# A change to a kernel

A Trainium2 kernel in raw Bass. Each change is traced through the code before it is run; then its result is given, and at the end why.

## The inputs

From the reference program:

~~~python
kernel_name = 'mk_lm_tower_d1_tok_ids768_r4_bd8a55'
~~~

The reference program's inputs, by name, type and shape:

~~~text
x: int32 [16, 128]
itok_BS_0_15: int32 [16, 128]
itok_BS_0_3: int32 [16, 128]
itok_BS_0_9999: int32 [16, 128]
itok_BS_0_2047: int32 [16, 128]
fside_BS_age_tau: float32 [16, 128]
fside_BS_delays_tau: float32 [16, 128]
L0_tok_word_table: float32 [8000, 192]
L0_tok_modalities_table: float32 [16, 192]
L0_tok_seg_table: float32 [4, 192]
L0_tok_npi_table: float32 [2500, 192]
L0_tok_posi_table: float32 [512, 192]
L0_tok_age_w: float32 [1, 191]
L0_tok_age_b: float32 [191]
L0_tok_age_w0: float32 [1, 1]
L0_tok_age_b0: float32 [1]
L0_tok_delay_w: float32 [1, 191]
L0_tok_delay_b: float32 [191]
L0_tok_delay_w0: float32 [1, 1]
L0_tok_delay_b0: float32 [1]
L0_tok_ln_gamma: float32 [192]
L0_tok_ln_beta: float32 [192]
L0_attn_qkv_w: float32 [576, 192]
L0_attn_qkv_b: float32 [576]
L0_attn_proj_w: float32 [192, 192]
L0_attn_proj_b: float32 [192]
L0_attn_q_norm_w: float32 [16]
L0_attn_k_norm_w: float32 [16]
L0_ffn_ln_w: float32 [192]
L0_ffn_w_router: float32 [192, 16]
L0_ffn_wi: float32 [16, 192, 768]
L0_ffn_wo: float32 [16, 768, 192]
~~~

## The kernel

This version passes the check below. Parts that the changes do not touch are left out, as marked.

~~~python
from contextlib import ExitStack
import concourse.bass as bass
from concourse import mybir
F32 = mybir.dt.float32
BF16 = mybir.dt.bfloat16
I32 = mybir.dt.int32
U32 = mybir.dt.uint32
ALU = mybir.AluOpType
ACT = mybir.ActivationFunctionType
AX = mybir.AxisListType.X
P = 128
NSEQ = 16
D = 192
HALF = D // 2
HEADS = 12
HD = D // HEADS
GROUPS = 3
CHUNKS = HEADS // GROUPS
HPAD = 32
NE = 16
CAP = 64
FF = 768
FC = FF // P
SLOTS = NSEQ * CAP
SPLIT = SLOTS // P
NLISTS = NE * SPLIT
WCOL = 2 * FF + FC * D
GW = GROUPS * HPAD
MODAL_V, SEG_V, WORD_V, NPI_V, POS_V = 16, 4, 8000, 2500, 512
T2V = D - 1
NPAIR = NSEQ // 2
NBLK = (NSEQ * P - NE) // P + NE
ROW = 2 * D + 1
BIG = float(1 << 20)
RSQRT_BITS = 1597463007.0
ROUND = 12582912.0
TWO_PI = 6.283185307179586
TWO_PI_HI = 6.28125
TWO_PI_LO = TWO_PI - TWO_PI_HI
PI_BELOW = 3.1415925
LN_EPS, NORM_EPS, RMS_EPS = 1e-12, 1e-5, 1e-6
SHARED = 7048
ARENA_FIRST = 10
def tower_kernel(nc, t, out):
    assert NBLK == 31
    ctx = ExitStack()
    with ctx:
        def sb(name, shape, dt=F32):
            return ctx.enter_context(nc.sbuf_tensor(name, shape, dt))
        sems = {}
        def sem(name):
            if name not in sems:
                sems[name] = ctx.enter_context(nc.semaphore("s_" + name))
            return sems[name]
        weights = sb("weights", [P, NE * WCOL])
        w_by_expert = weights[:, :].rearrange("p (e c) -> p e c", e=NE)
        shared = sb("shared", [P, SHARED])
        def carver(ap, start, end):
            at = [start]
            def carve(cols):
                a = at[0]
                at[0] += cols
                assert at[0] <= end, (at[0], end)
                return ap[:, a:a + cols]
            return carve
        arena = carver(weights, ARENA_FIRST * WCOL, NE * WCOL)
        share_a = carver(shared, 0, SHARED)
        share_b = carver(shared, 0, SHARED)
        terms = [arena(6 * D) for _ in range(2)]
        turns = [arena(2 * D) for _ in range(2)]
        xn = [arena(D) for _ in range(2)]
        xT = [arena(2 * P) for _ in range(2)]
        squares = [arena(2 * D) for _ in range(2)]
        qk_pad = [arena(2 * HEADS * HPAD) for _ in range(2)]
        kT16 = [arena(CHUNKS * P // 2).bitcast(BF16) for _ in range(2)]
        qT16 = [arena(CHUNKS * P // 2).bitcast(BF16) for _ in range(2)]
        kT = [arena(CHUNKS * P) for _ in range(2)]
        qT = [arena(HEADS * P) for _ in range(2)]
        v_aug = [arena(HEADS * HPAD) for _ in range(2)]
        h_all = arena(NSEQ * D)
        oT = [arena(2 * P) for _ in range(2)]
        pvT = [arena(HEADS * HPAD), share_a(HEADS * HPAD)]
        nT = oT
        probsT = [share_a(HEADS * P) for _ in range(2)]
        row = [share_a(ROW) for _ in range(2)]
# ... lines 86 to 91 left out
        res = [share_b(D) for _ in range(2)]
        grow = [share_b(ROW) for _ in range(4)]
        gT = [share_b(2 * P) for _ in range(2)]
        wi_now = [share_b(2 * FF) for _ in range(2)]
        ident = sb("ident", [P, P])
        identb = sb("identb", [P, 3, P], BF16)
        guard16 = [sb(f"guard16{u}", [P, HEADS], BF16) for u in range(2)]
        guardT = [sb(f"guardT{u}", [HEADS, P], BF16) for u in range(2)]
        wrout = sb("wrout", [HALF, 2, NE])
        vectors = sb("vectors", [P, 7, D])
        t2v_w, t2v_b = vectors[:, 0:2, :], vectors[:, 2:4, :]
        gamma_bc, beta_bc, lnw_bc = (vectors[:, k, :] for k in (4, 5, 6))
        tau = sb("tau", [P, 2, NSEQ])
        ids = sb("ids", [P, NSEQ, 4], I32)
# ... lines 106 to 109 left out
        qk_scale = sb("qk_scale", [GW, 1])
# ... lines 111 to 132 left out
        psum = [ctx.enter_context(nc.psum_tensor(f"psum{u}", [P, 4, 512], F32)) for u in range(2)]
        psum_s = [psum[u][:, 0:3, :] for u in range(2)]
        psum_m = [psum[u][:, 3, :] for u in range(2)]
        def cols(tile, start, n):
            return tile[:, start:start + n]
        STATS, MV, RSTD1, MV2, RSTD2, MV3, RSTD3, SSQ, RSTDN = 0, 8, 10, 12, 14, 16, 18, 20, 22
        NMR1, NMR2, NMR3, STATS3, RSUM, TOP, NEGTOP, EXPS, ZSUM, ONEH, SCR = 24, 25, 26, 28, 72, 84, 92, 93, 109, 110, 126
        TOPF, PRIO, BASE, KEEP, DEST, SPLITNO = 144, 145, 146, 147, 148, 149
        pair_dram = nc.dram_tensor("pair_rows", [MODAL_V * SEG_V, D], F32).ap()
        rows = nc.dram_tensor("token_rows", [NSEQ * P, ROW], F32).ap()
        lists = nc.dram_tensor("expert_lists", [P * NLISTS, 1], F32).ap()
        def freed(eng, semaphore, value):
            if not isinstance(value, int) or value > 0:
                eng.wait_ge(semaphore, value)
        def seqs(i):
            return [(u, 2 * i + u) for u in range(2)]
        def phase_b(eng, blocks):
            both = (0, 1)
            blocks(0, 0, both, both)
            blocks(1, 2, both, both)
            with eng.Fori(1, NBLK // 4 - 1) as d:
                blocks(2 * d, 0, both, both)
                blocks(2 * d + 1, 2, both, both)
            blocks(NBLK // 2 - 3, 0, both, both)
            blocks(NBLK // 2 - 2, 2, both, (0,))
            blocks(NBLK // 2 - 1, 0, both, ())
            blocks(NBLK // 2, 2, (0,), ())
        def next_blocks(q):
            if isinstance(q, int) and q >= NBLK // 2 - 1:
                return (0,) if q == NBLK // 2 - 1 else ()
            return (0, 1)
        def further(i):
            return not isinstance(i, int) or i + 3 < NPAIR
        def phase_a(start, eng, back, route):
            start()
            back(0, True, True, False)
            with eng.Fori(1, NPAIR - 3) as i:
                back(i, True, True, True)
            back(NPAIR - 3, True, True, True)
            back(NPAIR - 2, True, False, True)
            back(NPAIR - 1, False, False, True)
            route(NPAIR - 1)
        assert ARENA_FIRST - 4 == NPAIR - 2
        EARLY = 4
        N_CONST = 6
        LG = 0
# ... lines 179 to 181 left out
            def load(name, dst, src):
                sp.dma_start(dst, src).then_inc(sem(name), 16)
# ... lines 184 to 198 left out
            def load_expert(e):
                sp.dma_start(w_by_expert[0:HALF, e, 0:2 * FF].rearrange("p (k f) -> p k f", k=2),
                             t["wi"][e].rearrange("(k p) f -> p k f", p=HALF)).then_inc(sem("weights"), 16)
                sp.dma_start(w_by_expert[:, e, 2 * FF:WCOL].rearrange("p (k f) -> p k f", k=FC),
                             t["wo"][e].rearrange("(k p) f -> p k f", p=P)).then_inc(sem("weights"), 16)
            def load_expert_at(e):
                at = e * WCOL
                sp.dma_start(weights[0:HALF, bass.ds(at, 2 * FF)].rearrange("p (k f) -> p k f", k=2),
                             t["wi"][bass.ds(e, 1), :, :].rearrange("o (k p) f -> p (o k) f", p=HALF)).then_inc(sem("weights"), 16)
                sp.dma_start(weights[:, bass.ds(at + 2 * FF, FC * D)].rearrange("p (k f) -> p k f", k=FC),
                             t["wo"][bass.ds(e, 1), :, :].rearrange("o (k p) f -> p (o k) f", p=P)).then_inc(sem("weights"), 16)
            def store_and_load(i, experts):
                for u, n in seqs(i):
                    sp.wait_ge(sem("out0"), n + 1)
                    sp.dma_start(out[bass.ds(n * P, P), :], x2[u]).then_inc(sem("out_plain"), 16)
                    sp.dma_start(rows[bass.ds(n * P, P), :], row[u]).then_inc(sem("out_plain"), 16)
                for e in experts:
                    load_expert_at(e)
# ... lines 217 to 237 left out
        def _(pool):
# ... lines 239 to 241 left out
            def arrived(name, value):
                if isinstance(value, int):
                    pool.wait_ge(sem(name), value)
                else:
                    pool.wait_ge(sem(name), turn[name])
                    pool.reg_add(turn[name], turn[name], 1)
            nc.gpsimd.memset(ident[:, :], 0.0).then_inc(sem("g"), 1)
            nc.gpsimd.memset(identb[:, :, :], 1.0).then_inc(sem("g"), 1)
            pool.wait_ge(sem("g"), 2)
            nc.gpsimd.affine_select(out=ident[:, :], in_=ident[:, :], compare_op=ALU.not_equal, fill=1.0,
# ... lines 252 to 254 left out
            nc.gpsimd.affine_select(out=identb[:, 0, :], in_=identb[:, 0, :], compare_op=ALU.is_ge, fill=0.0,
                                    base=0, pattern=[[1, P]], channel_multiplier=-1).then_inc(sem("ident"), 1)
            nc.gpsimd.memset(mhalf[:, :], -0.5).then_inc(sem("g"), 1)
            nc.gpsimd.iota(expert_iota[:, :], [[1, NE]], base=0, channel_multiplier=0,
                           allow_small_or_imprecise_dtypes=True).then_inc(sem("ident"), 1)
            nc.gpsimd.iota(token_iota[:, :], [[P, NSEQ]], base=0, channel_multiplier=1,
                           allow_small_or_imprecise_dtypes=True).then_inc(sem("ident"), 1)
            nc.gpsimd.iota(list_edge[:, :], [[P, SPLIT]], base=P, channel_multiplier=0,
                           allow_small_or_imprecise_dtypes=True).then_inc(sem("ident"), 1)
            nc.gpsimd.iota(blk_idx[:, :], [[1, NBLK]], base=0, channel_multiplier=0,
                           allow_small_or_imprecise_dtypes=True).then_inc(sem("ident"), 1)
            for u in range(2):
                nc.gpsimd.memset(qT[u][0:GW, :], 0.0).then_inc(sem("zeros"), 1)
            G = nc.gpsimd
            def gather_tables(i, u):
                n = 2 * i + u
                freed(pool, sem("summed"), 2 * i)
                G.tensor_copy(idx4[u][:, :], ids[:, bass.ds(n, 1), :].rearrange("p a k -> p (a k)")).then_inc(sem("idx4"), 1)
                arrived("idx4", n + 1)
                for k, table in enumerate((t["word_table"], t["npi_table"], t["posi_table"], pair_dram)):
                    if k == 3 and isinstance(i, int) and n == 0:
                        pool.wait_ge(sem("pair_stored"), 16)
                    G.indirect_dma_start(
                        out=terms[u][:, k * D:(k + 1) * D], out_offset=None, in_=table,
                        in_offset=bass.IndirectOffsetOnAxis(ap=idx4[u][:, k:k + 1], axis=0),
                    ).then_inc(sem(f"gathered{u}"), 16)
            def power(i, src, made, done):
                for u, n in seqs(i):
                    pool.wait_ge(sem(made), n + 1)
                    G.tensor_tensor(cols(small[u], src[1], 1), cols(small[u], src[0], 1), mhalf[:, :], ALU.pow).then_inc(sem(done), 1)
            def embed(i):
                power(i, (MV + 1, RSTD1), "var1", "rstd1")
            def scale_shift(i):
                for u, n in seqs(i):
                    h = h_all[:, bass.ds(n * D, D)]
                    pool.wait_ge(sem("ident"), 7)
                    pool.wait_ge(sem("ln1a"), n + 1)
                    G.tensor_tensor(h, h, gamma_bc, ALU.mult).then_inc(sem("ln1b"), 1)
                for u, n in seqs(i):
                    h = h_all[:, bass.ds(n * D, D)]
                    pool.wait_ge(sem("ident"), 7)
                    pool.wait_ge(sem("ln1b"), n + 1)
                    G.tensor_tensor(h, h, beta_bc, ALU.add).then_inc(sem("h"), 1)
            def unrouted(i, u):
                n = 2 * i + u
                arrived("rp", n + 1)
                G.tensor_scalar(x2[u], row[u][:, 0:D], row[u][:, 2 * D:2 * D + 1], None, ALU.mult).then_inc(sem("rp_n"), 1)
                pool.wait_ge(sem("rp_n"), n + 1)
                G.tensor_tensor(x2[u], x2[u], row[u][:, D:2 * D], ALU.add).then_inc(sem("out0"), 1)
            def enlist(i, u):
                arrived("dest", 2 * i + u + 1)
                G.indirect_dma_start(
                    out=lists, out_offset=bass.IndirectOffsetOnAxis(ap=slot_i[u][:, :], axis=0),
                    in_=tok_col[u][:, :], in_offset=None, bounds_check=P * NLISTS - 1, oob_is_err=False,
                ).then_inc(sem("listed"), 16)
            def start():
                for i in range(2):
                    for u in range(2):
                        gather_tables(i, u)
                    embed(i)
                    if i == 0:
                        pool.wait_ge(sem("vectors"), 32)
                    scale_shift(i)
                    power(i, (MV2 + 1, RSTD2), "var2", "rstd2")
                for u in range(2):
                    gather_tables(2, u)
                pool.wait_ge(sem("lists0"), 16)
            def route(i):
                unrouted(i, 0)
                enlist(i, 0)
                enlist(i, 1)
                unrouted(i, 1)
# ... lines 327 to 352 left out
            def gather_rows(q, k0, us):
                for u in us:
                    arrived("gidx", 2 * q + u + 1)
                    G.indirect_dma_start(
                        out=grow[k0 + u], out_offset=None, in_=rows,
                        in_offset=bass.IndirectOffsetOnAxis(ap=gidx[k0 + u][:, :], axis=0),
                    ).then_inc(sem(f"rows{k0 + u}"), 16)
            def blocks(q, k0, us, ahead):
                for u in us:
                    arrived("res", 2 * q + u + 1)
                    G.indirect_dma_start(
                        out=out, out_offset=bass.IndirectOffsetOnAxis(ap=oidx[u][:, :], axis=0),
                        in_=res[u], in_offset=None, bounds_check=NSEQ * P - 1, oob_is_err=False,
                    ).then_inc(sem(f"scattered{u}"), 16)
                gather_rows(q + 2, k0, ahead)
# ... lines 368 to 371 left out
        def _(act):
            S = nc.scalar
            def normalize(dst, src, u, rstd, nmr):
                return S.activation(dst, src, ACT.Identity, scale=cols(small[u], rstd, 1), bias=cols(small[u], nmr, 1))
            def sines(i):
                for u, n in seqs(i):
                    r = turns[u].rearrange("p (k d) -> p k d", k=2)
                    a = terms[u][:, 4 * D:6 * D].rearrange("p (k d) -> p k d", k=2)
                    act.wait_ge(sem("reduced"), n + 1)
                    S.activation(a[:, :, 0:T2V], r[:, :, 0:T2V], ACT.Sin).then_inc(sem("sin"), 1)
            def ln1(i):
                for u, n in seqs(i):
                    h = h_all[:, bass.ds(n * D, D)]
                    act.wait_ge(sem("nmr1"), n + 1)
                    normalize(h, h, u, RSTD1, NMR1).then_inc(sem("ln1a"), 1)
            def attn_in(i):
                for u, n in seqs(i):
                    act.wait_ge(sem("nmr2"), n + 1)
                    freed(act, sem("p_xT"), 2 * i)
                    normalize(xn[u], h_all[:, bass.ds(n * D, D)], u, RSTD2, NMR2).then_inc(sem("xn"), 1)
            def turn_x(i, u):
                act.wait_ge(sem("p_xT"), 2 * i + u + 1)
                S.copy(xT[u][0:HALF, :], psum_s[u][0:HALF, 2, 0:2 * P]).then_inc(sem("xT"), 1)
            def squared(i):
                for u, n in seqs(i):
                    act.wait_ge(sem("p_qkv"), n + 1)
                    freed(act, sem("ssqk0"), 2 * i)
                    S.activation(squares[u], psum_s[u][:, 0, 0:2 * D], ACT.Square).then_inc(sem("sq"), 1)
            def values(i, u):
                n = 2 * i + u
                act.wait_ge(sem("p_qkv"), n + 1)
                freed(act, sem("p_pv"), n - 1 if not isinstance(i, int) or i else 0)
                S.copy(v_aug[u].rearrange("p (h d) -> p h d", d=HPAD)[:, :, 0:HD],
                       psum_s[u][:, 1, 0:D].rearrange("p (h d) -> p h d", d=HD)).then_inc(sem("v"), 1)
            def copy_pv(i, u):
                act.wait_ge(sem("p_pv"), 2 * i + u + 1)
                S.copy(pvT[u], psum_m[u][:, 0:HEADS * HPAD]).then_inc(sem("pvT"), 1)
            def turn_16(i, u):
                n = 2 * i + u
                act.wait_ge(sem("p_kT"), n + 1)
                S.copy(kT16[u][0:GW, :], psum_s[u][0:GW, 2, :]).then_inc(sem("kT16"), 1)
                act.wait_ge(sem("p_qT0"), n + 1)
                S.activation(qT16[u][0:GW, :], psum_s[u][0:GW, 1, :], ACT.Copy, scale=qk_scale[0:GW, 0:1]).then_inc(sem("qT16"), 1)
            def turn_qk(i, u):
                S.copy(kT[u][0:GW, :], psum_s[u][0:GW, 2, :])
                for g in range(GROUPS):
                    r = slice(g * HPAD, (g + 1) * HPAD)
                    last = S.activation(qT[u][r, :].rearrange("p (c g t) -> p c g t", c=CHUNKS, g=GROUPS)[:, :, g, :],
                                        psum_s[u][r, 1, :].rearrange("p (c t) -> p c t", c=CHUNKS), ACT.Copy, scale=qk_scale[r, 0:1])
                last.then_inc(sem("qT"), 1)
            def turn_guard(i, u):
                act.wait_ge(sem("p_guardT"), 2 * i + u + 1)
                S.activation(guardT[u][:, :], psum_m[u][0:HEADS, 2 * P:3 * P], ACT.Copy, scale=-1.0).then_inc(sem("guardT"), 1)
            def turn_n(i, u):
                act.wait_ge(sem("p_nT"), 2 * i + u + 1)
                S.copy(nT[u][0:HALF, :], psum_m[u][0:HALF, 2 * P:4 * P]).then_inc(sem("nT"), 1)
            def exp_logits(i):
                for u, n in seqs(i):
                    act.wait_ge(sem("negtop"), n + 1)
                    act.wait_ge(sem("topi"), n + 1)
                    S.activation(cols(small[u], EXPS, NE), psum_m[u][:, LG:LG + NE], ACT.Exp,
                                 bias=cols(small[u], NEGTOP, 1), accum_out=cols(small[u], ZSUM, 1)).then_inc(sem("zsum"), 1)
            def exp_scores(i, u):
                act.wait_ge(sem("p_sT"), 2 * i + u + 1)
                S.activation(probsT[u], psum_s[u].rearrange("p b c -> p (b c)"), ACT.Exp).then_inc(sem("probs"), 1)
            def start():
                sines(0)
# ... lines 439 to 441 left out
                turn_x(0, 1)
                sines(1)
                squared(0)
                values(0, 0)
                values(0, 1)
                act.wait_ge(sem("qk_scale"), 1)
                act.wait_ge(sem("zeros"), 4)
                for u in range(2):
                    turn_16(0, u)
                    turn_qk(0, u)
                ln1(1)
                turn_guard(0, 0)
                sines(2)
            def route(i):
                turn_n(i, 0)
                turn_n(i, 1)
                exp_logits(i)
            def back(i, with_front, with_tok, with_route):
# ... lines 460 to 477 left out
                copy_pv(i, 0)
                if with_front:
                    values(i + 1, 0)
                copy_pv(i, 1)
                if with_front:
                    values(i + 1, 1)
                    turn_16(i + 1, 0)
                    turn_qk(i + 1, 0)
                for u, n in seqs(i):
                    act.wait_ge(sem("p_oT"), n + 1)
                    S.copy(oT[u][0:HALF, :], psum_m[u][0:HALF, 2 * P:4 * P]).then_inc(sem("oT"), 1)
                if with_front:
                    turn_16(i + 1, 1)
                    turn_qk(i + 1, 1)
                    turn_guard(i + 1, 0)
                for u, n in seqs(i):
                    act.wait_ge(sem("nmr3"), n + 1)
                    freed(act, sem("out_plain"), 64 * i)
                    normalize(x2[u], h1[u], u, RSTD3, NMR3).then_inc(sem("x2"), 1)
                for u, n in seqs(i):
                    act.wait_ge(sem("x2"), n + 1)
                    S.activation(o_sb[u], x2[u], ACT.Square, accum_out=cols(small[u], SSQ + 1, 1)).then_inc(sem("ssq"), 1)
                if further(i):
                    sines(i + 3)
            phase_a(start, act, back, route)
            def turn_rows(q, us, u):
                if u in us:
                    act.wait_ge(sem("b_gT"), 2 * q + u + 1)
                    S.copy(gT[u][0:HALF, :], psum[u][0:HALF, 2, 0:2 * P]).then_inc(sem("gT"), 1)
            def relu(q, u):
                act.wait_ge(sem("b_hid"), 2 * q + u + 1)
                freed(act, sem("b_y"), 2 * q + u - 1 if not isinstance(q, int) or q else 0)
                S.activation(hidT[u], psum[u][:, 0:2, :].rearrange("p b c -> p (b c)")[:, 0:FC * P], ACT.Relu).then_inc(sem("hidT"), 1)
            def blocks(q, k0, us, ahead):
                after = next_blocks(q)
                for u in us:
                    relu(q, u)
                for u in after:
                    turn_rows(q + 1, after, u)
            turn_rows(0, (0, 1), 0)
            turn_rows(0, (0, 1), 1)
            act.wait_ge(sem("planned"), 1)
            phase_b(act, blocks)
        @block.vector
        def _(dve):
            V = nc.vector
            logit_turn = dve.alloc_register("turn_logit")
            dve.reg_mov(logit_turn, 1)
            for u in range(2):
                for tile in (xT[u], oT[u]):
                    V.memset(tile[HALF:HALF + 1, :], 1.0).then_inc(sem("ones"), 1)
                V.memset(v_aug[u].rearrange("p (h d) -> p h d", d=HPAD)[:, :, HD:HD + 1], 1.0).then_inc(sem("ones"), 1)
                V.memset(v_aug[u].rearrange("p (h d) -> p h d", d=HPAD)[:, :, HD + 1:HPAD], 0.0).then_inc(sem("ones"), 1)
            V.memset(tokens[:, :], 0.0).then_inc(sem("zeroed"), 1)
            V.memset(total[:, :], 0.0).then_inc(sem("total"), 1)
# ... lines 533 to 539 left out
            for k, rows in tables:
                dve.wait_ge(sem("wrap"), len(tables) + k + 1)
                V.tensor_scalar(wrapped[:, k, :], wrapped[:, k, :], 0.0, float(rows - 1), ALU.max, ALU.min).then_inc(sem("wrap"), 1)
            dve.wait_ge(sem("wrap"), 3 * len(tables))
            V.tensor_copy(ids[:, :, 0:3], wrapped[:, 0:3, :].rearrange("p k n -> p n k")).then_inc(sem("ids"), 1)
            V.scalar_tensor_tensor(ids[:, :, 3], wrapped[:, 3, :], float(SEG_V), wrapped[:, 4, :], ALU.mult, ALU.add).then_inc(sem("ids"), 1)
            dve.wait_ge(sem("pair_parts"), 32)
            V.tensor_tensor(pair_table[:, 0:D], pair_table[:, 0:D], pair_table[:, D:2 * D], ALU.add).then_inc(sem("pair_sum"), 1)
            for u in range(2):
                V.memset(qk_pad[u], 0.0).then_inc(sem("zeros"), 1)
            dve.wait_ge(sem("vectors"), 32)
            dve.wait_ge(sem("ident"), 7)
            def reduce_args(i):
                a = [terms[u][:, 4 * D:6 * D].rearrange("p (k d) -> p k d", k=2) for u in range(2)]
                for u, n in seqs(i):
                    freed(dve, sem("summed"), 2 * i)
                    for k in range(2):
                        V.scalar_tensor_tensor(a[u][:, k, :], t2v_w[:, k, :], tau[:, k, bass.ds(n, 1)], t2v_b[:, k, :],
                                               ALU.mult, ALU.add).then_inc(sem("arg"), 1)
                r = [turns[u].rearrange("p (k d) -> p k d", k=2) for u in range(2)]
                for u, n in seqs(i):
                    dve.wait_ge(sem("arg"), 2 * n + 2)
                    freed(dve, sem("sin"), 2 * i)
                    V.tensor_scalar(r[u], a[u], 1.0 / TWO_PI, ROUND, ALU.mult, ALU.add).then_inc(sem("turn0"), 1)
                for u, n in seqs(i):
                    dve.wait_ge(sem("turn0"), n + 1)
                    V.tensor_scalar(r[u], r[u], ROUND, None, ALU.subtract).then_inc(sem("turn1"), 1)
            def reduce_args_on(i):
                a = [terms[u][:, 4 * D:6 * D].rearrange("p (k d) -> p k d", k=2) for u in range(2)]
                r = [turns[u].rearrange("p (k d) -> p k d", k=2) for u in range(2)]
                for u, n in seqs(i):
                    x = a[u][:, :, 0:T2V]
                    dve.wait_ge(sem("turn1"), n + 1)
                    V.scalar_tensor_tensor(x, r[u][:, :, 0:T2V], -TWO_PI_HI, x, ALU.mult, ALU.add).then_inc(sem("turn2"), 1)
                for u, n in seqs(i):
                    x, y = a[u][:, :, 0:T2V], r[u][:, :, 0:T2V]
                    dve.wait_ge(sem("turn2"), n + 1)
                    V.scalar_tensor_tensor(y, y, -TWO_PI_LO, x, ALU.mult, ALU.add).then_inc(sem("turn3"), 1)
                for u, n in seqs(i):
                    y = r[u][:, :, 0:T2V]
                    dve.wait_ge(sem("turn3"), n + 1)
                    V.tensor_scalar(y, y, PI_BELOW, -PI_BELOW, ALU.min, ALU.max).then_inc(sem("reduced"), 1)
            def variance(i, src, source, made, stats_at, mv_at, eps, tag):
                for u, n in seqs(i):
# ... lines 584 to 594 left out
            def shift(i, mv_at, rstd_at, nmr_at, tag):
                for u, n in seqs(i):
                    s = small[u]
                    dve.wait_ge(sem("rstd" + tag), n + 1)
                    V.scalar_tensor_tensor(cols(s, nmr_at, 1), cols(s, mv_at, 1), -1.0, cols(s, rstd_at, 1),
                                           ALU.mult, ALU.mult).then_inc(sem("nmr" + tag), 1)
            def h_of(u, n):
                return h_all[:, bass.ds(n * D, D)]
            def sum_terms(i):
                for u, n in seqs(i):
                    dve.wait_ge(sem("sin"), n + 1)
                    dve.wait_ge(sem(f"gathered{u}"), 64 * (i + 1))
                    V.tensor_reduce(h_of(u, n), terms[u].rearrange("p (k d) -> p d k", k=6), AX, ALU.add).then_inc(sem("summed"), 1)
                variance(i, h_of, "summed", "var1", STATS, MV, LN_EPS, "1")
            def second_norm(i):
                variance(i, h_of, "h", "var2", STATS, MV2, NORM_EPS, "2")
                shift(i, MV2, RSTD2, NMR2, "2")
            def head_norm(i):
                for u, n in seqs(i):
                    dve.wait_ge(sem("sq"), n + 1)
                    V.tensor_reduce(ms_qk[:, u, :], squares[u].rearrange("p (h d) -> p h d", d=HD), AX, ALU.add).then_inc(sem("ssqk0"), 1)
                v, y, w = (x[:, :, :].rearrange("p u h -> p (u h)") for x in (ms_qk, rs_qk, nr_qk))
                dve.wait_ge(sem("ssqk0"), 2 * i + 2)
                V.tensor_scalar(v, v, 1.0 / HD, RMS_EPS, ALU.mult, ALU.add).then_inc(sem("ssqk"), 1)
                dve.wait_ge(sem("ssqk"), i + 1)
                V.tensor_scalar(y.bitcast(I32), v.bitcast(I32), -0.5, RSQRT_BITS, ALU.mult, ALU.add).then_inc(sem("guess"), 1)
                dve.wait_ge(sem("guess"), i + 1)
                for k in range(3):
                    V.scalar_tensor_tensor(w, y, -0.5, y, ALU.mult, ALU.mult).then_inc(sem("newton"), 1)
                    dve.wait_ge(sem("newton"), 9 * i + 3 * k + 1)
                    V.tensor_tensor(w, w, v, ALU.mult).then_inc(sem("newton"), 1)
                    dve.wait_ge(sem("newton"), 9 * i + 3 * k + 2)
                    V.scalar_tensor_tensor(y, w, 1.5, y, ALU.add, ALU.mult).then_inc(sem("newton"), 1)
                    dve.wait_ge(sem("newton"), 9 * i + 3 * k + 3)
                for u, n in seqs(i):
                    V.tensor_tensor(qk_pad[u].rearrange("p (h d) -> p h d", d=HPAD)[:, :, 0:HD],
                                    psum_s[u][:, 0, 0:2 * D].rearrange("p (h d) -> p h d", d=HD),
                                    rs_qk[:, u, :].unsqueeze(2).broadcast_to([P, 2 * HEADS, HD]), ALU.mult).then_inc(sem("qk"), 1)
            def guard(i, u):
                dve.wait_ge(sem("p_guard"), 2 * i + u + 1)
                V.tensor_reduce(guard16[u][:, :].rearrange("p (c g) -> p g c", c=CHUNKS),
                                psum_s[u].rearrange("p g (c m) -> p g c m", m=P), AX,
                                ALU.max).then_inc(sem("guard"), 1)
            def attended(i, u):
                n = 2 * i + u
                pv = psum_m[u][:, 0:HEADS * HPAD].rearrange("p (h d) -> p h d", d=HPAD)
                dve.wait_ge(sem("p_pvback"), n + 1)
                freed(dve, sem("ssq"), 2 * i)
                V.reciprocal(cols(small[u], RSUM, HEADS), pv[:, :, HD]).then_inc(sem("rsum"), 1)
                dve.wait_ge(sem("rsum"), n + 1)
                V.tensor_tensor(o_sb[u].rearrange("p (h d) -> p h d", d=HD), pv[:, :, 0:HD],
                                cols(small[u], RSUM, HEADS).unsqueeze(2).broadcast_to([P, HEADS, HD]),
                                ALU.mult).then_inc(sem("o"), 1)
            def residual(i):
                for u, n in seqs(i):
                    dve.wait_ge(sem("p_y"), n + 1)
                    freed(dve, sem("base"), 2 * i)
                    V.tensor_tensor(h1[u], psum_m[u][:, 0:D], h_of(u, n), ALU.add).then_inc(sem("h1"), 1)
                variance(i, lambda u, n: h1[u], "h1", "var3", STATS3, MV3, NORM_EPS, "3")
            def experts_in(i):
                for u, n in seqs(i):
                    s = small[u]
                    dve.wait_ge(sem("ssq"), n + 1)
                    V.tensor_scalar(cols(s, SSQ, 1), cols(s, SSQ + 1, 1), 1.0 / D, RMS_EPS, ALU.mult, ALU.add).then_inc(sem("ssq_e"), 1)
                for u, n in seqs(i):
                    dve.wait_ge(sem("rstdn"), n + 1)
                    freed(dve, sem("out_plain"), 64 * i)
                    V.scalar_tensor_tensor(row[u][:, 0:D], x2[u], cols(small[u], RSTDN, 1), lnw_bc,
                                           ALU.mult, ALU.mult).then_inc(sem("normed"), 1)
            def choose(i):
                for u, n in seqs(i):
                    if isinstance(i, int):
                        dve.wait_ge(sem("p_logit"), n + 1)
                    else:
                        dve.wait_ge(sem("p_logit"), logit_turn)
                        dve.reg_add(logit_turn, logit_turn, 1)
                    V.max(cols(small[u], TOP, 8), psum_m[u][:, LG:LG + NE]).then_inc(sem("top"), 1)
                for u, n in seqs(i):
                    s = small[u]
                    dve.wait_ge(sem("top"), n + 1)
                    V.tensor_scalar(cols(s, NEGTOP, 1), cols(s, TOP, 1), -1.0, None, ALU.mult).then_inc(sem("negtop"), 1)
                    V.max_index(top_i[u][:, :], cols(s, TOP, 8), psum_m[u][:, LG:LG + NE]).then_inc(sem("topi"), 1)
                for u, n in seqs(i):
                    dve.wait_ge(sem("topi"), n + 1)
# ... lines 679 to 685 left out
            def place(i):
                for u, n in seqs(i):
# ... lines 688 to 698 left out
                    V.scalar_tensor_tensor(total[:, :], psum_m[u][:, LG + 2 * NE:LG + 3 * NE], float(CAP), total[:, :],
                                           ALU.min, ALU.add).then_inc(sem("total"), 1)
                for u, n in seqs(i):
                    s = small[u]
# ... lines 703 to 726 left out
            def start():
# ... lines 728 to 730 left out
                shift(0, MV, RSTD1, NMR1, "1")
                second_norm(0)
                reduce_args(1)
                reduce_args_on(1)
                dve.wait_ge(sem("const"), 16 * N_CONST)
                V.scalar_tensor_tensor(qk_scale[:, :], qk_norm[:, 0:1], HD ** -0.5, qk_norm[:, 1:2], ALU.mult, ALU.mult).then_inc(sem("qk_scale"), 1)
                dve.wait_ge(sem("zeros"), 4)
                head_norm(0)
                sum_terms(1)
                shift(1, MV, RSTD1, NMR1, "1")
                guard(0, 0)
                guard(0, 1)
                second_norm(1)
                reduce_args(2)
                reduce_args_on(2)
            def route(i):
                choose(i)
                place(i)
# ... lines 749 to 776 left out
            def planned(ins):
                steps[0] += 1
                ins.then_inc(sem("plan"), 1)
                dve.wait_ge(sem("plan"), steps[0])
# ... lines 781 to 785 left out
            def over(v):
                return v.unsqueeze(1).broadcast_to([P, NBLK, NE])
# ... lines 788 to 802 left out
            def pick_rows(q, k0, us):
                for u in us:
                    j = 2 * q + u
                    at = dve.value_load(blk_list[0:1, bass.ds(j, 1)], min_val=0, max_val=NLISTS - 1)
                    if not isinstance(q, int) or q >= 2:
                        dve.wait_ge(sem(f"rows{k0 + u}"), 8 * (q - k0 // 2))
                    V.tensor_copy(gidx[k0 + u][:, :], tokens[:, bass.ds(at, 1)]).then_inc(sem("gidx"), 1)
            def take_wi(q, us):
                for u in us:
                    at = dve.value_load(blk_col[0:1, bass.ds(2 * q + u, 1)], min_val=0, max_val=(NE - 1) * WCOL)
                    freed(dve, sem("b_hid"), 2 * q + u - 1 if not isinstance(q, int) or q else 0)
                    V.tensor_copy(wi_now[u][0:HALF, :], weights[0:HALF, bass.ds(at, 2 * FF)]).then_inc(sem("wi_now"), 1)
            def blocks(q, k0, us, ahead):
                pick_rows(q + 2, k0, ahead)
                take_wi(q + 1, next_blocks(q))
                for u in us:
                    j = 2 * q + u
                    at = dve.value_load(blk_list[0:1, bass.ds(j, 1)], min_val=0, max_val=NLISTS - 1)
                    freed(dve, sem(f"scattered{u}"), 16 * q)
                    V.tensor_tensor(oidx[u][:, :], tokens[:, bass.ds(at, 1)], blk_pen[:, bass.ds(j, 1)], ALU.add).then_inc(sem("oidx"), 1)
                    dve.wait_ge(sem("b_y"), j + 1)
                    dve.wait_ge(sem("oidx"), j + 1)
# ... lines 825 to 843 left out
        def _(pe):
            T = nc.tensor
            def halves(dst, src, done):
                T.transpose(dst(0), src[:, 0:HALF], ident[:, :])
                T.transpose(dst(1), src[:, HALF:D], ident[:, :]).then_inc(sem(done), 1)
            def over_d(dst, xt, w, start, width, bias):
                k1 = HALF + 1 if bias else HALF
                T.matmul(dst, xt[0:HALF, 0:P], w[0:HALF, 0, start:start + width], start=True, stop=False)
                return T.matmul(dst, xt[0:k1, P:2 * P], w[0:k1, 1, start:start + width], start=False, stop=True)
            def k_pad(u):
                return qk_pad[u][:, HEADS * HPAD:]
            def turn_x(i, u):
                pe.wait_ge(sem("xn"), 2 * i + u + 1)
                freed(pe, sem("probs"), 2 * i + u - 1)
                halves(lambda k: psum_s[u][0:HALF, 2, k * P:(k + 1) * P], xn[u], "p_xT")
            def qkv(i, u):
                pe.wait_ge(sem("xT"), 2 * i + u + 1)
                over_d(psum_s[u][:, 0, 0:2 * D], xT[u], wqkv, 0, 2 * D, True)
                over_d(psum_s[u][:, 1, 0:D], xT[u], wqkv, 2 * D, D, True).then_inc(sem("p_qkv"), 1)
            def turn_qk(i, u):
                n = 2 * i + u
                pe.wait_ge(sem("qk"), n + 1)
                for c in range(CHUNKS):
                    last = T.transpose(psum_s[u][0:GW, 2, c * P:(c + 1) * P], k_pad(u)[:, c * GW:(c + 1) * GW], ident[:, :])
                last.then_inc(sem("p_kT"), 1)
                pe.wait_ge(sem("v"), n + 1)
                for c in range(CHUNKS):
                    last = T.transpose(psum_s[u][0:GW, 1, c * P:(c + 1) * P], qk_pad[u][:, c * GW:(c + 1) * GW], ident[:, :])
                last.then_inc(sem("p_qT0"), 1)
            def guard_scores(i, u):
                n = 2 * i + u
                pe.wait_ge(sem("qT16"), n + 1)
                pe.wait_ge(sem("kT16"), n + 1)
                pe.wait_ge(sem("qT"), n + 1)
                for h in range(HEADS):
                    c, g = divmod(h, GROUPS)
                    rows_ = slice(g * HPAD, g * HPAD + HD)
                    last = T.matmul(psum_s[u][:, g, c * P:(c + 1) * P], qT16[u][rows_, c * P:(c + 1) * P],
                                    kT16[u][rows_, c * P:(c + 1) * P], start=True, stop=True)
                last.then_inc(sem("p_guard"), 1)
            def turn_guard(i, u):
                pe.wait_ge(sem("guard"), 2 * i + u + 1)
                freed(pe, sem("h1"), 2 * i + u - 1 if not isinstance(i, int) or i else 0)
                T.matmul(psum_m[u][0:HEADS, 2 * P:3 * P], guard16[u][:, :], identb[:, 2, :], start=True, stop=True).then_inc(sem("p_guardT"), 1)
            def scores_T(i, u):
                pe.wait_ge(sem("guard"), 2 * i + u + 1)
                flat = psum_s[u].rearrange("p b c -> p (b c)")
                for c in range(CHUNKS):
                    at, end = c * GROUPS * P, (c + 1) * GROUPS * P
                    while at < end:
                        to = min(end, (at // 512 + 1) * 512)
                        T.matmul(flat[:, at:to], kT[u][0:GW, c * P:(c + 1) * P], qT[u][0:GW, at:to], start=at % 512 == 0, stop=False)
                        at = to
            def subtract_guard(i, u):
                pe.wait_ge(sem("guardT"), 2 * i + u + 1)
                flat = psum_s[u].rearrange("p b c -> p (b c)")
                for h in range(HEADS):
                    last = T.matmul(flat[:, h * P:(h + 1) * P], identb[0:HEADS, 2, h:h + 1].broadcast_to([HEADS, P]),
                                    guardT[u][:, :], start=False, stop=h % 4 == 3)
                last.then_inc(sem("p_sT"), 1)
            def attend(i, u):
                pe.wait_ge(sem("probs"), 2 * i + u + 1)
                freed(pe, sem("total"), 2 * i + 1 if not isinstance(i, int) or i else 0)
                for h in range(HEADS):
                    c, g = divmod(h, P // HPAD)
                    last = T.matmul(psum_m[u][g * HPAD:(g + 1) * HPAD, c * P:(c + 1) * P], v_aug[u][:, h * HPAD:(h + 1) * HPAD],
                                    probsT[u][:, h * P:(h + 1) * P], start=True, stop=True)
                last.then_inc(sem("p_pv"), 1)
            def turn_pv(i, u):
                pe.wait_ge(sem("pvT"), 2 * i + u + 1)
                for c in range(HEADS * HPAD // P):
                    last = T.transpose(psum_m[u][:, c * P:(c + 1) * P], pvT[u][:, c * P:(c + 1) * P], ident[:, :])
                last.then_inc(sem("p_pvback"), 1)
            def turn_o(i, u):
                pe.wait_ge(sem("o"), 2 * i + u + 1)
                halves(lambda k: psum_m[u][0:HALF, (2 + k) * P:(3 + k) * P], o_sb[u], "p_oT")
            def project(i, u):
                pe.wait_ge(sem("oT"), 2 * i + u + 1)
                over_d(psum_m[u][:, 0:D], oT[u], wproj, 0, D, True).then_inc(sem("p_y"), 1)
            def turn_n(i, u):
                pe.wait_ge(sem("normed"), 2 * i + u + 1)
                halves(lambda k: psum_m[u][0:HALF, (2 + k) * P:(3 + k) * P], row[u], "p_nT")
            def logits(i, u):
                pe.wait_ge(sem("nT"), 2 * i + u + 1)
                over_d(psum_m[u][:, LG:LG + NE], nT[u], wrout, 0, NE, False).then_inc(sem("p_logit"), 1)
            def places(i, u):
                n = 2 * i + u
                pe.wait_ge(sem("oneh16"), n + 1)
                pe.wait_ge(sem("zsum"), n + 1)
                T.matmul(psum_m[u][:, LG + NE:LG + 2 * NE], identb[:, 0, :], onehot16[u][:, :], start=True, stop=True)
                T.matmul(psum_m[u][:, LG + 2 * NE:LG + 3 * NE], identb[:, 1, :], onehot16[u][:, :], start=True, stop=True).then_inc(sem("p_prio"), 1)
            def start():
                for stage in (turn_x, qkv, turn_qk, guard_scores):
                    for u in range(2):
                        stage(0, u)
                turn_guard(0, 0)
            def route(i):
                for stage in (turn_n, logits, places):
                    for u in range(2):
                        stage(i, u)
# ... lines 944 to 987 left out
            def turn_rows(q, k0, us, u):
                if u in us:
                    pe.wait_ge(sem(f"rows{k0 + u}"), 8 * (q - k0 // 2) + 16)
                    halves(lambda k: psum[u][0:HALF, 2, k * P:(k + 1) * P], grow[k0 + u], "b_gT")
# ... lines 992 to 1017 left out
def kernel(**inputs):
# ... lines 1019 to 1047 left out
    t = {k[3:]: nc.dram_tensor(k, v.shape, mybir.dt.from_np(v.dtype), kind="ExternalInput").ap()
         for k, v in arrays.items()}
    out = nc.dram_tensor("tower_out", [NSEQ * P, D], F32, kind="ExternalOutput").ap()
# ... lines 1051 to 1054 left out
~~~

## The check

Each version is built for the chip and then run in the instruction-level simulator with its race detector on. The run must end, and the outputs must be finite and agree with the reference within bounds. A version can fail by a data race, a semaphore race, a deadlock, NaN or inf, wrong values, a read of memory that it has not written, or a refusal by the build. The simulator fills memory that was never written with NaN and refuses most reads of bytes that still belong to an earlier tile.

## Change 1, to the kernel above

~~~diff
--- before.py
+++ after.py
@@ -72,10 +72,8 @@
         xT = [arena(2 * P) for _ in range(2)]
         squares = [arena(2 * D) for _ in range(2)]
         qk_pad = [arena(2 * HEADS * HPAD) for _ in range(2)]
-        kT16 = [arena(CHUNKS * P // 2).bitcast(BF16) for _ in range(2)]
-        qT16 = [arena(CHUNKS * P // 2).bitcast(BF16) for _ in range(2)]
         kT = [arena(CHUNKS * P) for _ in range(2)]
-        qT = [arena(HEADS * P) for _ in range(2)]
+        qT = [arena(CHUNKS * P) for _ in range(2)]
         v_aug = [arena(HEADS * HPAD) for _ in range(2)]
         h_all = arena(NSEQ * D)
         oT = [arena(2 * P) for _ in range(2)]
@@ -263,8 +261,6 @@
                            allow_small_or_imprecise_dtypes=True).then_inc(sem("ident"), 1)
             nc.gpsimd.iota(blk_idx[:, :], [[1, NBLK]], base=0, channel_multiplier=0,
                            allow_small_or_imprecise_dtypes=True).then_inc(sem("ident"), 1)
-            for u in range(2):
-                nc.gpsimd.memset(qT[u][0:GW, :], 0.0).then_inc(sem("zeros"), 1)
             G = nc.gpsimd
             def gather_tables(i, u):
                 n = 2 * i + u
@@ -406,19 +402,12 @@
             def copy_pv(i, u):
                 act.wait_ge(sem("p_pv"), 2 * i + u + 1)
                 S.copy(pvT[u], psum_m[u][:, 0:HEADS * HPAD]).then_inc(sem("pvT"), 1)
-            def turn_16(i, u):
+            def turn_qk(i, u):
                 n = 2 * i + u
                 act.wait_ge(sem("p_kT"), n + 1)
-                S.copy(kT16[u][0:GW, :], psum_s[u][0:GW, 2, :]).then_inc(sem("kT16"), 1)
+                S.copy(kT[u][0:GW, :], psum_s[u][0:GW, 2, :]).then_inc(sem("kT"), 1)
                 act.wait_ge(sem("p_qT0"), n + 1)
-                S.activation(qT16[u][0:GW, :], psum_s[u][0:GW, 1, :], ACT.Copy, scale=qk_scale[0:GW, 0:1]).then_inc(sem("qT16"), 1)
-            def turn_qk(i, u):
-                S.copy(kT[u][0:GW, :], psum_s[u][0:GW, 2, :])
-                for g in range(GROUPS):
-                    r = slice(g * HPAD, (g + 1) * HPAD)
-                    last = S.activation(qT[u][r, :].rearrange("p (c g t) -> p c g t", c=CHUNKS, g=GROUPS)[:, :, g, :],
-                                        psum_s[u][r, 1, :].rearrange("p (c t) -> p c t", c=CHUNKS), ACT.Copy, scale=qk_scale[r, 0:1])
-                last.then_inc(sem("qT"), 1)
+                S.activation(qT[u][0:GW, :], psum_s[u][0:GW, 1, :], ACT.Copy, scale=qk_scale[0:GW, 0:1]).then_inc(sem("qT"), 1)
             def turn_guard(i, u):
                 act.wait_ge(sem("p_guardT"), 2 * i + u + 1)
                 S.activation(guardT[u][:, :], psum_m[u][0:HEADS, 2 * P:3 * P], ACT.Copy, scale=-1.0).then_inc(sem("guardT"), 1)
@@ -445,9 +434,7 @@
                 values(0, 0)
                 values(0, 1)
                 act.wait_ge(sem("qk_scale"), 1)
-                act.wait_ge(sem("zeros"), 4)
                 for u in range(2):
-                    turn_16(0, u)
                     turn_qk(0, u)
                 ln1(1)
                 turn_guard(0, 0)
@@ -481,13 +468,11 @@
                 copy_pv(i, 1)
                 if with_front:
                     values(i + 1, 1)
-                    turn_16(i + 1, 0)
                     turn_qk(i + 1, 0)
                 for u, n in seqs(i):
                     act.wait_ge(sem("p_oT"), n + 1)
                     S.copy(oT[u][0:HALF, :], psum_m[u][0:HALF, 2 * P:4 * P]).then_inc(sem("oT"), 1)
                 if with_front:
-                    turn_16(i + 1, 1)
                     turn_qk(i + 1, 1)
                     turn_guard(i + 1, 0)
                 for u, n in seqs(i):
@@ -734,7 +719,7 @@
                 reduce_args_on(1)
                 dve.wait_ge(sem("const"), 16 * N_CONST)
                 V.scalar_tensor_tensor(qk_scale[:, :], qk_norm[:, 0:1], HD ** -0.5, qk_norm[:, 1:2], ALU.mult, ALU.mult).then_inc(sem("qk_scale"), 1)
-                dve.wait_ge(sem("zeros"), 4)
+                dve.wait_ge(sem("zeros"), 2)
                 head_norm(0)
                 sum_terms(1)
                 shift(1, MV, RSTD1, NMR1, "1")
@@ -872,14 +857,13 @@
                 last.then_inc(sem("p_qT0"), 1)
             def guard_scores(i, u):
                 n = 2 * i + u
-                pe.wait_ge(sem("qT16"), n + 1)
-                pe.wait_ge(sem("kT16"), n + 1)
+                pe.wait_ge(sem("kT"), n + 1)
                 pe.wait_ge(sem("qT"), n + 1)
                 for h in range(HEADS):
                     c, g = divmod(h, GROUPS)
                     rows_ = slice(g * HPAD, g * HPAD + HD)
-                    last = T.matmul(psum_s[u][:, g, c * P:(c + 1) * P], qT16[u][rows_, c * P:(c + 1) * P],
-                                    kT16[u][rows_, c * P:(c + 1) * P], start=True, stop=True)
+                    last = T.matmul(psum_s[u][:, g, c * P:(c + 1) * P], qT[u][rows_, c * P:(c + 1) * P],
+                                    kT[u][rows_, c * P:(c + 1) * P], start=True, stop=True)
                 last.then_inc(sem("p_guard"), 1)
             def turn_guard(i, u):
                 pe.wait_ge(sem("guard"), 2 * i + u + 1)
@@ -887,27 +871,26 @@
                 T.matmul(psum_m[u][0:HEADS, 2 * P:3 * P], guard16[u][:, :], identb[:, 2, :], start=True, stop=True).then_inc(sem("p_guardT"), 1)
             def scores_T(i, u):
                 pe.wait_ge(sem("guard"), 2 * i + u + 1)
-                flat = psum_s[u].rearrange("p b c -> p (b c)")
-                for c in range(CHUNKS):
-                    at, end = c * GROUPS * P, (c + 1) * GROUPS * P
-                    while at < end:
-                        to = min(end, (at // 512 + 1) * 512)
-                        T.matmul(flat[:, at:to], kT[u][0:GW, c * P:(c + 1) * P], qT[u][0:GW, at:to], start=at % 512 == 0, stop=False)
-                        at = to
+                for h in range(HEADS):
+                    c, g = divmod(h, GROUPS)
+                    rows_ = slice(g * HPAD, g * HPAD + HD)
+                    T.matmul(psum_s[u][:, g, c * P:(c + 1) * P], kT[u][rows_, c * P:(c + 1) * P],
+                             qT[u][rows_, c * P:(c + 1) * P], start=c == 0, stop=False)
             def subtract_guard(i, u):
                 pe.wait_ge(sem("guardT"), 2 * i + u + 1)
-                flat = psum_s[u].rearrange("p b c -> p (b c)")
                 for h in range(HEADS):
-                    last = T.matmul(flat[:, h * P:(h + 1) * P], identb[0:HEADS, 2, h:h + 1].broadcast_to([HEADS, P]),
-                                    guardT[u][:, :], start=False, stop=h % 4 == 3)
+                    c, g = divmod(h, GROUPS)
+                    last = T.matmul(psum_s[u][:, g, c * P:(c + 1) * P], identb[0:HEADS, 2, h:h + 1].broadcast_to([HEADS, P]),
+                                    guardT[u][:, :], start=False, stop=c == CHUNKS - 1)
                 last.then_inc(sem("p_sT"), 1)
             def attend(i, u):
                 pe.wait_ge(sem("probs"), 2 * i + u + 1)
                 freed(pe, sem("total"), 2 * i + 1 if not isinstance(i, int) or i else 0)
                 for h in range(HEADS):
                     c, g = divmod(h, P // HPAD)
+                    at = (h % GROUPS * CHUNKS + h // GROUPS) * P
                     last = T.matmul(psum_m[u][g * HPAD:(g + 1) * HPAD, c * P:(c + 1) * P], v_aug[u][:, h * HPAD:(h + 1) * HPAD],
-                                    probsT[u][:, h * P:(h + 1) * P], start=True, stop=True)
+                                    probsT[u][:, at:at + P], start=True, stop=True)
                 last.then_inc(sem("p_pv"), 1)
             def turn_pv(i, u):
                 pe.wait_ge(sem("pvT"), 2 * i + u + 1)
~~~

### Trace

1. The diff, hunk by hunk.
 - Arena: kT16 and qT16 go; qT shrinks from HEADS*P = 1536 to CHUNKS*P = 512 columns.
 - Pool: the two `memset(qT[u]...)` and their increments of `zeros` go.
 - ACT: `turn_16` and the three-part copy become one `turn_qk`, incrementing `kT` and `qT`; the wait on `zeros` 4 and the `turn_16` calls go.
 - DVE: the wait on `zeros` becomes 2.
 - PE `guard_scores`: fp32 qT, kT; waits on `kT` and `qT`.
 - PE `scores_T`: twelve per-head matmuls, bank g, columns c*128.
 - PE `subtract_guard`: the same bank and column layout, with a new stop rule.
 - PE `attend`: probsT is read at a permuted offset.

2. Arena space and positions. WCOL = 1536 + 1152 = 2688, so the arena has 16128 columns. Before: terms to 2304, turns 3072, xn 3456, xT 3968, squares 4736, qk_pad 6272, kT16 6784, qT16 7296, kT 8320, qT 11392, v_aug 12160, h_all 15232, oT 15744, pvT 16128, exactly full. After: qk_pad 6272, kT 7296, qT 8320, v_aug 9088, h_all 12160, oT 12672, pvT 13056. It fits.

3. Does the move matter to the expert loads that reuse the arena? Experts 10 to 15 take 2688 columns each. h_all leaves experts 14 and 15 for 13 and 14; oT leaves 15 for 14. `assert ARENA_FIRST - 4 == NPAIR - 2` allots six in-loop loads, experts 4 to 9, below the arena. The waits before loading 10 to 15 are left out. If they were staged per expert, some expert could now need a later wait; if they follow the end of phase A, nothing changes. No printed line decides it, so it remains a risk without a finding.

4. Semaphore `zeros`. The remaining printed increments are DVE's `V.memset(qk_pad[u], 0.0).then_inc(sem("zeros"), 1)`, u = 0 and 1: total 2. `dve.wait_ge(sem("zeros"), 2)` needs both, and `head_norm(0)` then writes the first 16 columns of each head slot. The threshold is reachable. ACT's wait ordered its qT writes after the Pool memset; that memset is gone.

5. Who writes the qT and kT bytes? `S.copy(kT[u][0:GW, :], ...)` and `S.activation(qT[u][0:GW, :], ...)` each write 96 rows by 512 columns. PE reads rows g*32 to g*32+15, columns c*128 to c*128+127, all inside. The PSUM source is written by transposes of 96 columns for c = 0..3, so every copied byte is initialised; qk_pad's padding is zero.

6. Counts for `kT` and `qT`. Each is incremented once per sequence, u = 0 then 1: n = 0 gives 1, n = 1 gives 2, n = 15 gives 16. `guard_scores` waits n + 1 on both. ACT's order in `back` is turn_qk(i+1, 0), then oT copies, then turn_qk(i+1, 1). The oT copies need p_oT of pair i, a dependency that already separated the two calls. The first trip has waits 1 and 2, a middle trip i = 3 has 7 and 8, the last 15 and 16. No printed line increments `kT` elsewhere.

7. Are kT and qT overwritten while PE reads them? Before `turn_qk(i + 1, 0)` ACT passes both `copy_pv(i, 0)` and `copy_pv(i, 1)`, each waiting on `p_pv`. `attend` increments p_pv after `probs`, which follows p_sT, raised by the last matmul of `subtract_guard(i, u)`. Matmuls complete in program order, as the Trainium skill's TensorE page states. The accumulating guard matmuls must follow that sequence's scores, so the reads of kT and qT precede the overwrite.

8. PSUM before `guard_scores`. It writes banks 0, 1 and 2 of psum_s[u]. Bank 2 is read by the kT copy and bank 1 by the qT copy, both waited on. Bank 0 is read by `squared` and `head_norm`; `qk` was waited on in PE's `turn_qk`. The earlier second reading of banks 1 and 2 no longer exists. DVE's `guard` reads all three banks, and `scores_T` waits on `guard`. Closed.

9. Operand legality. Both operands of each changed matmul of `guard_scores` and `scores_T` are fp32, start at partition 0, 32 or 64, have 16 rows and produce [128, 128] inside one bank. lhsT and rhs share their partitions. `subtract_guard` keeps two bf16 operands.

10. Accumulation bits. h = 0, 1, 2 carry start=True in banks 0, 1, 2, clearing each whole bank. h = 3..11 have start=False on fresh columns, so the clear bits make them overwrite and set. No later start falls in the same bank. `subtract_guard` then adds to the same twelve blocks; stops come at h = 9, 10, 11, one per bank. The Trainium skill's PSUM page gives exactly this first-matmul-only idiom for disjoint columns.

11. Row tiles. Can two write one bank at once? Within guard_scores and scores_T, row tile g writes only bank g. But `subtract_guard` uses rows 0 to 11, the first row tile, into all banks. Scores h = 10 writes bank 1 from partitions 32 to 47; guard h = 1 writes bank 1 from row tile 0, with scores h = 11 and guard h = 0 between them. `guardT` need not follow scores_T. The PSUM page warns of a collision between row tiles on silicon, so program order alone does not settle this for the chip. The bytes have one queue's issue order, and matmuls finish in it; what separates the calls in `back` is left out. This is a possible B, if the simulator models it.

12. Head layout. exp_scores flattens bank g, chunk c to (g*4 + c)*128. `attend` reads at = (h % 3 * 4 + h // 3)*128: h = 0 gives 0, h = 1 gives 512, h = 5 (c = 1, g = 2) gives 1152, h = 11 gives 1408. These match bank g = h % 3, c = h // 3. at is taken from h, so the local `c, g = divmod(h, 4)` does not disturb it. The last slice ends at 1536, the width of probsT.

13. Values. The fp32 guard is the row maximum, ordered c*3 + g by the unchanged rearrange, and the one-hot column h picks guardT row h. Any per-query shift cancels against the ones column of v_aug. Scores take the scale once, in qT. Dropping the block-diagonal zeros loses no term.

14. Weighing. The printed dataflow, counts, layout and bits all agree. Two places stay open: the row tiles of step 11 and the unseen loader of step 3. The riskiest new access is the guard matmul accumulating into bank 1 behind a score from another row tile; for the bytes, in-order PE completion closes it. The forecast is a pass, with a race as the main alternative.

Verdict before the run: it passes the check (chance of passing: 69 in 100).

### Result

The version failed with a data race.

~~~text
PsumBankConflict: PSUM bank conflict (core 0): PE WRITE(psum0) and the earlier PE WRITE(psum0) both use PSUM bank 1, partitions 0-31, and nothing orders them: the earlier instruction is PE instruction #64 and engine PE is only synchronized with PE instructions through #53. PSUM collision: two Tensor Engine matmuls from different row tiles (stationary operands at SBUF partitions 32 and 0, tiling mode 32x128) write the same PSUM bank quadrant (partitions 0-127 and 0-127) without ordering. The PE array runs different row tiles of one tiling mode concurrently; on trn2 this is NRT error 1004 (PSUM_COLLISION) at 4 or more fp32 columns per matmul and silently wrong sums at 1-2 columns.
Prior Instruction I-3581 :  PE Matmult out=[dt.float32@psum0_set+896:[[2048, 128], [1, 128]]] in=[dt.float32@weights_set+1410816:[[43008, 16], [1, 128]], dt.float32@weights_set+1409792:[[43008, 16], [1, 128]]] start_tensor_calc=False stop_tensor_calc=False tile_size=(32, 128) tile_position=(32, 0) 
Current Instruction I-3585 :  PE Matmult out=[dt.float32@psum0_set+512:[[2048, 128], [1, 128]]] in=[dt.bfloat16@guardT0_set:[[128, 12], [1, 128]], dt.bfloat16@identb_set+257:[[384, 12], [0, 128]]] start_tensor_calc=False stop_tensor_calc=False tile_size=(32, 128) tile_position=(0, 0) 
~~~

## Trying a fix

Step 11 found it. I-3581 is score h = 10 (+896: bank 1, chunk 3, tile_position (32, 0)); I-3585 is guard h = 1 (+512, identb +257, tile_position (0, 0)). PE is synchronized only through #53, before #64; this repair makes `subtract_guard` wait for the scores' completion, covering bank 2 too.

~~~diff
--- before.py
+++ after.py
@@ -875,8 +875,10 @@
                     c, g = divmod(h, GROUPS)
                     rows_ = slice(g * HPAD, g * HPAD + HD)
-                    T.matmul(psum_s[u][:, g, c * P:(c + 1) * P], kT[u][rows_, c * P:(c + 1) * P],
-                             qT[u][rows_, c * P:(c + 1) * P], start=c == 0, stop=False)
+                    last = T.matmul(psum_s[u][:, g, c * P:(c + 1) * P], kT[u][rows_, c * P:(c + 1) * P],
+                                    qT[u][rows_, c * P:(c + 1) * P], start=c == 0, stop=False)
+                last.then_inc(sem("p_scored"), 1)
             def subtract_guard(i, u):
                 pe.wait_ge(sem("guardT"), 2 * i + u + 1)
+                pe.wait_ge(sem("p_scored"), 2 * i + u + 1)
                 for h in range(HEADS):
                     c, g = divmod(h, GROUPS)
~~~

Score h = 11 of each sequence raises `p_scored` once, and matmuls complete in order, so the wait for 2 * i + u + 1 orders all twelve scores before the first guard matmul in every bank. The guard matmuls share one row tile. The count reaches 16, and one semaphore replaces one that the change removed. The call order is left out but likely follows the sequences. The main remaining risk is step 3: the shifted arena under an unseen loader. Chance of passing: 77 in 100.

The patched version failed with a data race.

~~~text
RaceCondition: Single-core race (core 0)
WRITE(weights) without proper synchronization with prior op READ(weights) which is PE instruction #1167, but this WRITE is only synchronized with PE instructions through #1164. The current op is SDMA packets on HWDGE queue of SP (qSPDynamicHW) engines 0,1,2,3,4,5,6,7,8,9,10,11,12,13,14,15 (#67 on engine 0).
Prior Instruction I-4433 :  PE Matmult wait:S[s_total]>=15 out=[dt.float32@psum0_set+1536:[[2048, 32], [1, 128]]] in=[dt.float32@shared_set+384:[[7048, 128], [1, 128]], dt.float32@weights_set+35200:[[43008, 128], [1, 32]]] start_tensor_calc=True stop_tensor_calc=True tile_size=(128, 32) tile_position=(0, 0) 
[cut]
~~~

### A second try, on top of the first

The row-tile collision no longer shows; a fault it hid does, the risk of step 3. The prior READ, I-4433, waits for `total` >= 15, so it is `attend(7, 0)`, h = 0. The arena starts at 10 * 2688 = 26880, and 35200 - 26880 = 8320 is `v_aug[0]`. Dropping kT16 and qT16 (1024 columns) and shrinking qT (2048) moved it from 11392, in expert 14, into expert 13 (8064 to 10752). The WRITE is an SP DMA, likely expert 13's load, synchronized through PE #1164 only, short of the read #1167. The loader's waits are left out; likely they follow the old layout. `h_all`, `oT` and `pvT[0]` moved down equally. The repair tried here puts all four back, 3072 columns up; a later wait would need unseen lines.

~~~diff
--- before.py
+++ after.py
@@ -75,4 +75,5 @@
         kT = [arena(CHUNKS * P) for _ in range(2)]
         qT = [arena(CHUNKS * P) for _ in range(2)]
+        arena(2 * HEADS * P)
         v_aug = [arena(HEADS * HPAD) for _ in range(2)]
         h_all = arena(NSEQ * D)
~~~

The gap is 2 * 12 * 128 = 3072 columns: `v_aug` starts at 11392 again, and `pvT[0]` ends at 16128, the arena's exact size. `kT` and `qT` stay at 6272 to 8320, in experts 12 and 13. Expert 12 already held part of `kT[1]` and expert 13 both `qT` tiles, so their unseen waits likely cover the last scores. Nothing reads the gap. A loader wait tied to a narrower read is the remaining risk. Chance of passing: 88 in 100.

The patched version passed the check.

The patched version passes; it was not run on a chip. The wait on `p_scored` and the gap cure both faults. They give up any overlap of a sequence's last scores with its first guard matmuls, and the 3072 columns the change had freed. A later wait in the loader is another place. Which load raced, and its waits, are guesses at left-out lines. Expert 13 did not hold "both `qT` tiles": `qT[1]` ended at 11392, in expert 14.

## Why change 1 failed

The deciding rule is on the Trainium skill's PSUM page: different row tiles of one tiling mode may not write one bank at once, and software must order them. A chip would be harmed too, with error 1004, where the writes overlap. Before the change, scores used `kT[u][0:GW, ...]`, which starts at partition 0, as the guard does.

The second rule is one of reuse: a DMA may overwrite a tile whose last use is a compute engine's, here a matmul's read, only behind a wait or an explicit drain that covers that use. The old arena layout protected `v_aug`, which lay where a later load lands.

The trace in hindsight. Step 11 found the exact pair, and even noted that "`guardT` need not follow scores_T". It then left this as "a possible B, if the simulator models it", and step 14 kept it open, closing it only "for the bytes" with "in-order PE completion closes it". That settles only the bytes: finishing in order does not keep two row tiles from overlapping. The TensorE page shows tiles starting about 4 ns apart.

The printed code shows that the wait on `guardT` does not cover the scores of sequence 0: `scores_T` signals nothing, and `turn_guard(0, 0)` is issued in `start` and waits on `guard`, not on the scores. The tensor engine's `back` is left out, so only the message shows that no other wait stands between the two calls.

Step 10 is right about the bits, but the idiom it cites covers accumulation and not collisions. Step 13 calls the guard fp32; its maximum is taken from fp32 scores but stored in BF16 `guard16`.

Step 3 named the right risk and rightly called it undecided by the printed lines. It followed `h_all` and `oT` across the experts but not `v_aug`, which moved one expert down as well and was the tile in the second race.

To carry over. When a matmul's operands move to another start partition, list every other matmul that writes the same PSUM bank and compare their row tiles. Where tiles of one tiling mode differ, look for a wait that covers the earlier write, because program order on the tensor engine is not enough. When a tile in a shared arena changes size, recount where every tile behind it now lies, and compare the last use of each with the wait before the load that reuses those bytes.
